# A change to a kernel

A Trainium2 kernel in raw Bass. Each change is traced through the code before it is run; then its result is given, and at the end why.

## The inputs

The reference program's inputs, by name, type and shape:

~~~text
x: float32 [2, 1024, 256]
cond_1024: float32 [2, 256]
L0_cond_weight: float32 [1, 256, 256, 1]
L0_ffn_weight: float32 [256, 256]
L0_ffn_aux_weight1: float32 [256, 256]
L0_ffn_aux_weight2: float32 [256, 256]
L0_ffn_bias: float32 [256]
L1_cond_Wq1: float32 [256, 256]
L1_cond_bq1: float32 [256]
L1_cond_Wq2: float32 [256, 256]
L1_cond_bq2: float32 [256]
L1_cond_Wk1: float32 [256, 256]
L1_cond_bk1: float32 [256]
L1_cond_Wk2: float32 [256, 256]
L1_cond_bk2: float32 [256]
L1_cond_Wv: float32 [512, 256]
L1_cond_bv: float32 [256]
L1_cond_alpha: float32 []
L1_ffn_clip_x: float32 [1]
L1_ffn_clip_down: float32 [1]
L1_ffn_w_gate: float32 [704, 256]
L1_ffn_w_up: float32 [704, 256]
L1_ffn_w_down: float32 [256, 704]
~~~

## The kernel

This version passes the check below. Parts that the changes do not touch are left out, as marked.

~~~python
import math
from contextlib import ExitStack
import concourse.bass as bass
from concourse import mybir
P = 128
B, L, D, I = 2, 1024, 256, 704
DC = D // P
NQ = L // D
TOK = B * L
NT = TOK // P
TPB = L // P
HALF = 512
NH = TOK // HALF
NG = NH
IF = I // P
IREST = I - IF * P
IC = IF + 1
QMAX = 127.0
MAGIC = 1.5 * 2.0 ** 23
MIX_SCALE = 1.0 / math.sqrt(D)
ATT_SCALE = 1.0 / math.sqrt(D)
F32 = mybir.dt.float32
F32R = mybir.dt.float32r
BF16 = mybir.dt.bfloat16
ALU = mybir.AluOpType
ACT = mybir.ActivationFunctionType
X_AXIS = mybir.AxisListType.X
R_MAX = bass.bass_isa.ReduceOp.max
# ... lines 29 to 45 left out
def build_block(nc, x, cond, mix_w, l0_w, l0_a1, l0_a2, l0_bias, wq1, bq1, wq2, bq2, wk1, bk1, wk2, bk2,
# ... lines 47 to 49 left out
    def misc_reads(item):
        return sum(i[0] not in ("query", "value", "rank") for i in misc_order[:misc_at[item] + 1])
    units = [(i, tp * L) for tp in range(B) for i in range(IF)] + [(IF, 0)]
    NU = len(units)
    POOL_UNITS = [1, 3, 5, 7, 9]
    ROWS_FIRST = 4
    WARM0 = 30
    AHEAD = 1
    def units_upto(u, on_pool):
        return sum((v in POOL_UNITS) == on_pool for v in range(u + 1))
    def sums(u):
        return 3 if u == 0 else 2 * (u + 1)
# ... lines 62 to 70 left out
    def upto(piece, stage, engine):
        return sum(q[stage] == engine for q in pieces[:pieces.index(piece) + 1])
    with ExitStack() as ctx:
        def sb(name, shape, dt, scope=ctx):
            return scope.enter_context(nc.sbuf_tensor(name, shape, dt))
        def sem(name):
            return ctx.enter_context(nc.semaphore(name))
        ident = sb("ident", [P, P], F32)
        identb = sb("identb", [P, P], BF16)
        ones = sb("ones", [P, P], F32)
# ... lines 81 to 86 left out
        VW = D + 2
# ... lines 88 to 102 left out
        gus = sb("gus", [P, 12], F32)
        x1T = sb("x1T", [P, NH, DC, HALF], F32)
        with ExitStack() as scope:
            xn = sb("xn", [P, B, DC, NQ * D], F32, scope)
        with ExitStack() as scope:
            yst = sb("yst", [P, NH, DC, HALF], F32, scope)
        prob = sb("prob", [P, 2, L], F32)
        pth = sb("pth", [P, 2, TPB, P], F32R)
# ... lines 111 to 114 left out
        with ExitStack() as scope:
            wl = sb("wl", [P, DC, D], F32, scope)
            wmix = sb("wmix", [P, B, DC, D], F32, scope)
            wf = sb("wf", [P, DC, D], F32, scope)
            a1 = sb("a1", [P, DC, D], F32, scope)
            a2 = sb("a2", [P, DC, D], F32, scope)
            wq2s = sb("wq2s", [P, DC, D], F32, scope)
            wk2s = sb("wk2s", [P, DC, D], F32, scope)
            wq1s = sb("wq1s", [P, DC, D], F32, scope)
            wk1s = sb("wk1s", [P, DC, D], F32, scope)
        a1T, wfT = x1T[:, NH - 1, :, 0:D], x1T[:, NH - 1, :, D:2 * D]
        a12 = a1
        wqT, wkT = wf, wl
        with ExitStack() as scope:
            wgn = sb("wgn", [P, IC, D], F32, scope)
            wun = sb("wun", [P, IC, D], F32, scope)
            wdn = sb("wdn", [P, DC, I], F32, scope)
            w8g = sb("w8g", [P, IC * D], BF16, scope)
        w8 = [w8g] + [wgn[:, k * IC // 2:(k + 1) * IC // 2, :].bitcast(BF16).rearrange("p a b -> p (a b)")
                      for k in range(2)]
        sb("hold_weights", [P, 2 * IC * D + DC * I + IC * D // 2], F32)
        with ExitStack() as scope:
            xh = sb("xh", [P, B, DC, NQ * D], F32R, scope)
            xl = sb("xl", [P, B, DC, NQ * D], F32R, scope)
            x1h = sb("x1h", [P, B, DC, L], F32R, scope)
            x1l = sb("x1l", [P, B, DC, L], F32R, scope)
            vh = sb("vh", [P, NT, D], F32R, scope)
            vl = sb("vl", [P, NT, D], F32R, scope)
            with ExitStack() as inner:
                wTh = sb("wTh", [P, B, DC, D], F32R, inner)
                wTl = sb("wTl", [P, B, DC, D], F32R, inner)
                mh = sb("mh", [P, DC, D], F32R, inner)
                ml = sb("ml", [P, DC, D], F32R, inner)
            with ExitStack() as inner:
                ptl = sb("ptl", [P, 2, TPB, P], F32R, inner)
        with ExitStack() as scope:
            hid = sb("hid", [P, IF, TOK], F32, scope)
            hidr = sb("hidr", [P, L], F32, scope)
            hq = sb("hq", [P, IF, TOK], BF16, scope)
            hqr = sb("hqr", [P, L], BF16, scope)
            xq = sb("xq", [P, DC, TOK], BF16, scope)
            sil = sb("sil", [P, 4, L], F32, scope)
            upc = sb("upc", [P, 2, L], F32, scope)
        ps = ctx.enter_context(nc.psum_tensor("ps", [P, 8, HALF], F32))
        MISC = 7
        own_bank = {("out", NT - 1): 6, ("down", 0): 4, ("down", 1): 5, ("up", 1): 7}
        def attended(j):
            return ps[:, 6, (j % 2) * D:(j % 2 + 1) * D] if j < NT - 1 else ps[:, 3, 0:D]
        def probT_bank(j, a):
            return a + (4 if j < NT - 1 else 0)
        EARLY_V = 12
        cs = {}
        at = 0
        for name, n in (("ss", 4), ("s2", 4), ("rt", 4), ("r0", 4), ("t0", 4), ("dn", 4), ("ucol", 2), ("wbcol", 2),
                        ("q1", 4), ("prod", 4), ("bb", 2), ("bb0", 1), ("za", 2), ("zn", 2), ("ea", 2), ("se", 2),
                        ("re", 2), ("nap", 2), ("coef", 2), ("xs", 8), ("xsum", 4), ("vx", 4), ("vc", 4),
                        ("rcol", 4), ("ew", 2), ("sg", 2), ("sg127", 2), ("mx", 2), ("m2", 2), ("nb", 2), ("ls", 4),
                        ("rl", 2), ("am", 1), ("ama", 1), ("sx", 1), ("ix", 1), ("hm", 1), ("hma", 1), ("hs", 1),
                        ("ih", 1), ("dsc", 2), ("junk", 1)):
            cs[name] = (at, n)
            at += n
        assert at <= 160
        def col(name, i=0, n=1):
            a = cs[name][0] + i
            return small[:, a:a + n]
        def flat(t):
            return t.rearrange("p a b -> p (a b)")
        ld_rows, ld_scal, ld_y, ld_mix = sem("ld_rows"), sem("ld_scal"), sem("ld_y"), sem("ld_mix")
        ld_x = [[sem(f"ld_x{b}{c}") for c in range(DC)] for b in range(B)]
        ld_a1, ld_a2, ld_wf = sem("ld_a1"), sem("ld_a2"), sem("ld_wf")
        ld_qk, ld_v, ld_q1, ld_ffn = sem("ld_qk"), sem("ld_v"), sem("ld_q1"), sem("ld_ffn")
        zeroed, ident_ready, ones_ready = sem("zeroed"), sem("ident_ready"), sem("ones_ready")
        rowsT_ps, cols_ready = sem("rowsT_ps"), sem("cols_ready")
        v_ready, ss_ready, s2_ready, rt_ready, w_ready = (sem("v_ready"), sem("ss_ready"), sem("s2_ready"),
                                                          sem("rt_ready"), sem("w_ready"))
        wT_ps, wTh_ready, wTl_ready = sem("wT_ps"), sem("wTh_ready"), sem("wTl_ready")
        xh_ready, xl_ready, xl1_ready = sem("xh_ready"), sem("xl_ready"), sem("xl1_ready")
        foldT_ps, a1T_ready, wfT_ready, a12_ps, a12_ready = (sem("foldT_ps"), sem("a1T_ready"), sem("wfT_ready"),
                                                            sem("a12_ps"), sem("a12_ready"))
        m_ps, mh_ready, ml_ready = sem("m_ps"), sem("mh_ready"), sem("ml_ready")
        qkT_ps, wqT_ready, wkT_ready, g_ps = sem("qkT_ps"), sem("wqT_ready"), sem("wkT_ready"), sem("g_ps")
        gh_ready, gl_ready = sem("gh_ready"), sem("gl_ready")
        vec_ps, vec_ready, a1dot_ps = sem("vec_ps"), sem("vec_ready"), sem("a1dot_ps")
        za_ready, ea_ready = sem("za_ready"), sem("ea_ready")
        wv_ready = sem("wv_ready")
        ct_ps, cth_ready, ctl_ready = sem("ct_ps"), sem("cth_ready"), sem("ctl_ready")
        xT_ps, h_ps, tanh_ready = sem("xT_ps"), sem("h_ps"), sem("tanh_ready")
        x1T_ready, x1h_ready, x1l_ready = sem("x1T_ready"), sem("x1h_ready"), sem("x1l_ready")
        q0_ps = sem("q0_ps")
        qh_ready, ql_ready = sem("qh_ready"), sem("ql_ready")
        v_ps, vh_ready, vl_ready = sem("v_ps"), sem("vh_ready"), sem("vl_ready")
        vxc_ready, rcol_ready = sem("vxc_ready"), sem("rcol_ready")
        misc_ps, misc_used = sem("misc_ps"), sem("misc_used")
        s_ps, nb_ready, p_ready = sem("s_ps"), sem("nb_ready"), sem("p_ready")
        t_ps, pth_ready, ptl_ready = sem("t_ps"), sem("pth_ready"), sem("ptl_ready")
        o_ps, o_ready = sem("o_ps"), sem("o_ready")
        sige_ready = sem("sige_ready")
        winv_ready, w8_ready = sem("winv_ready"), sem("w8_ready")
        pool_step, dve_step = sem("pool_step"), sem("dve_step")
        am_ready, ama_ready = sem("am_ready"), sem("ama_ready")
        scales_ready, xclip_ready = sem("scales_ready"), sem("xclip_ready")
        x0scaled_ready = sem("x0scaled_ready")
        ix_ready, xscaled_ready = sem("ix_ready"), sem("xscaled_ready")
        xq_ready, xq1_ready = sem("xq_ready"), sem("xq1_ready")
        gate_ps, up_ps, sil_ready, upc_ready = sem("gate_ps"), sem("up_ps"), sem("sil_ready"), sem("upc_ready")
        hid_dve, hid_pool = sem("hid_dve"), sem("hid_pool")
        hm_ready, hma_ready, ih_ready = sem("hm_ready"), sem("hma_ready"), sem("ih_ready")
        last_y_ready = sem("last_y_ready")
        scaled = {e: sem(f"scaled_{e}") for e in ("act", "pool")}
        clipped = {e: sem(f"clipped_{e}") for e in ("act", "pool")}
        hq_ready = {e: sem(f"hq_ready_{e}") for e in ("act", "pool")}
        yT_ps, yT_ready, y_ps, y_ready, stored = (sem("yT_ps"), sem("yT_ready"), sem("y_ps"), sem("y_ready"),
                                                  sem("stored"))
        def blocks(bank):
            return ps[:, bank, :].rearrange("p (c n) -> p c n", c=DC)
        def square(w):
            return w.rearrange("(c p) n -> p c n", p=P)
        def x_rows(b, c):
            return x[b].rearrange("(c p q) f -> c p (q f)", p=P, q=NQ)[c]
        def half(n):
            return slice((n % 2) * HALF, (n % 2 + 1) * HALF)
        def hidden(u):
            i, t = units[u]
            return hid[:, i, t:t + L] if i < IF else hidr[:]
        def piece_of(full, short, piece):
            n, i, count = piece[:3]
            s = slice(n * HALF, (n + 1) * HALF)
            return full[:, i:i + count, s] if i < IF else short[:, s]
        def multiplied(u):
            pool_has_it = u in POOL_UNITS
            return hid_pool if pool_has_it else hid_dve, units_upto(u, pool_has_it) + (not pool_has_it)
        block = ctx.enter_context(nc.Block())
        @block.sync
        def _(sp):
            sp.dma_start(wl[:], mix_w.rearrange("a (c p) n z -> p (a c) (n z)", p=P)).then_inc(ld_mix, 16)
            sp.dma_start(xn[:, 0, 0, :], x_rows(0, 0)).then_inc(ld_x[0][0], 16)
            sp.dma_start(a1[:], square(l0_a1)).then_inc(ld_a1, 16)
            sp.dma_start(wf[:], square(l0_w)).then_inc(ld_wf, 16)
            sp.dma_start(a2[:], square(l0_a2)).then_inc(ld_a2, 16)
            sp.dma_start(wq2s[:], square(wq2)).then_inc(ld_qk, 16)
            sp.dma_start(wk2s[:], square(wk2)).then_inc(ld_qk, 16)
            for c in range(DC):
                sp.dma_start(xn[:, 1, c, :], x_rows(1, c)).then_inc(ld_x[1][c], 16)
            sp.dma_start(wq1s[:], square(wq1)).then_inc(ld_q1, 16)
            sp.dma_start(wk1s[:], square(wk1)).then_inc(ld_q1, 16)
            sp.dma_start(wvf[:], wv.rearrange("(c p) n -> p c n", p=P)).then_inc(ld_v, 16)
            sp.wait_ge(g_ps, 1)
            sp.wait_ge(vec_ps, 1)
            for w, wn in ((w_gate, wgn), (w_up, wun)):
                sp.dma_start(wn[:, 0:IF, :], w[0:IF * P, :].rearrange("(c p) n -> p c n", p=P)).then_inc(ld_ffn, 16)
                for side in range(2):
                    sp.dma_start(wn[side * IREST:(side + 1) * IREST, IF, :], w[IF * P:I, :]).then_inc(ld_ffn, 16)
            sp.dma_start(wdn[:], w_down.rearrange("(c p) n -> p c n", p=P)).then_inc(ld_ffn, 16)
            for n in range(NH):
                b, q0 = n // 2, 2 * (n % 2)
                for oc in range(DC):
                    if n * DC + oc + 1 < NH * DC:
                        sp.wait_ge(y_ready, n * DC + oc + 1)
                    else:
                        sp.wait_ge(last_y_ready, 1)
                    sp.dma_start(out[b].rearrange("(c p q) f -> c p (q f)", p=P, q=NQ)[oc][:, q0 * D:(q0 + 2) * D],
                                 yst[:, n, oc, :]).then_inc(stored, 16)
            sp.wait_ge(stored, 16 * NH * DC)
        @block.scalar
        def _(act):
            act.dma_start(ybc[:], cond.partition_broadcast(P)).then_inc(ld_y, 16)
            act.dma_start(xn[:, 0, 1, :], x_rows(0, 1)).then_inc(ld_x[0][1], 16)
            act.wait_ge(ones_ready, 1)
            act.activation(col("junk"), ones[:, 0:1], ACT.Sqrt)
            def copy(dst, src, ready):
                act.activation(dst, src, ACT.Copy).then_inc(ready, 1)
            def row_norms():
                for k in range(0, B * DC, 2):
                    act.wait_ge(v_ready, k + 1)
                    act.activation(outT[:, 0, k * D:(k + 1) * D], wmix[:, k // DC, k % DC, :], ACT.Square,
                                   accum_out=col("ss", k)).then_inc(ss_ready, 1)
                act.wait_ge(s2_ready, 1)
                act.activation(col("rt", 0, 4), col("s2", 0, 4), ACT.Sqrt).then_inc(rt_ready, 1)
            def x_hi(b, c):
                act.wait_ge(ld_x[b][c], 16)
                copy(xh[:, b, c, :], xn[:, b, c, :], xh_ready)
            def mixT_hi(b):
                act.wait_ge(wT_ps, b + 1)
                copy(wTh[:, b], ps[:, 4 + b, :], wTh_ready)
            def mixed_hi(n):
                for c in range(DC):
                    act.wait_ge(ct_ps, n * DC + c + 1)
                    copy(cth[:, n % 2, c, :], ps[:, c, :], cth_ready)
            def layer0_out(n):
                for c in range(DC):
                    act.wait_ge(h_ps, n * DC + c + 1)
                    act.activation(x1T[:, n, c, :], ps[:, 2 + c, :], ACT.Tanh,
                                   bias=cols[:, C_BIAS + c:C_BIAS + c + 1]).then_inc(tanh_ready, 1)
                for c in range(DC):
                    act.wait_ge(x1T_ready, n * DC + c + 1)
                    copy(x1h[:, n // 2, c, half(n)], x1T[:, n, c, :], x1h_ready)
            row_norms()
            x_hi(0, 0)
            x_hi(0, 1)
            act.wait_ge(foldT_ps, 1)
            copy(a1T, blocks(6), a1T_ready)
            mixT_hi(0)
            mixT_hi(1)
            act.wait_ge(a12_ps, 1)
            copy(a12[:], blocks(2), a12_ready)
            x_hi(1, 0)
            mixed_hi(0)
# ... lines 322 to 324 left out
            act.wait_ge(m_ps, 1)
            copy(mh[:], blocks(3), mh_ready)
            act.wait_ge(qkT_ps, 1)
            copy(wqT[:], blocks(6), wqT_ready)
            layer0_out(0)
            act.wait_ge(g_ps, 1)
            copy(gh[:], ps[:, 6, :], gh_ready)
            mixed_hi(2)
            act.wait_ge(za_ready, 3)
# ... lines 334 to 340 left out
            for c in range(DC):
                copy(wvh[:, c, 0:D], wvf[:, DC + c, :], wv_ready)
            def query_hi(g, c, src):
                act.activation(xh[:, g // 2, c, half(g)], src, ACT.Identity, bias=col("ucol", c)).then_inc(qh_ready, 1)
# ... lines 345 to 349 left out
            def value_hi(v, bank):
                copy(vh[:, v, :], ps[:, bank, 0:D], vh_ready)
            def softmax(j):
                act.wait_ge(nb_ready, j + 1)
                if j >= 2:
                    act.wait_ge(t_ps, 2 * (j - 1))
                if j >= 4:
                    act.wait_ge(o_ready, j - 3)
                act.activation(prob[:, j % 2, :], ps[:, 2 * (j % 2):2 * (j % 2) + 2, :], ACT.Exp,
                               bias=col("nb", j % 2), scale=ATT_SCALE,
                               accum_out=col("ls", j % 4)).then_inc(p_ready, 1)
            def probT_hi(j):
                for a in range(2):
                    act.wait_ge(t_ps, 2 * j + a + 1)
                    if j >= 2:
                        act.wait_ge(o_ps, j - 1)
                    copy(pth[:, j % 2, a * 4:(a + 1) * 4, :], ps[:, probT_bank(j, a), :], pth_ready)
            def out_hi(j):
                act.wait_ge(misc_ps, misc_at[("out", j)] + 1)
                act.wait_ge(rcol_ready, DC)
                for c in range(DC):
                    ins = act.activation(outT[:, c, j * P:(j + 1) * P], ps[:, own_bank.get(("out", j), MISC), c * P:(c + 1) * P], ACT.Identity,
                                         bias=col("rcol", c * B + j // TPB))
                ins.then_inc(misc_used, 1)
# ... lines 374 to 405 left out
            probT_hi(NT - 2)
            probT_hi(NT - 1)
            out_hi(NT - 3)
            act.activation(col("junk"), ones[:, 0:1], ACT.Silu)
            for item in misc_order[misc_at[("out", NT - 2)]:]:
                if item[0] == "out":
                    out_hi(item[1])
                else:
                    extra_read(item)
            def round_off(dst, src, clipped, count, ready):
                act.wait_ge(clipped, count)
                act.activation(dst, src, ACT.Identity, bias=-MAGIC).then_inc(ready, 1)
            def x_round(n):
                for c in range(DC):
                    s = slice(n * HALF, (n + 1) * HALF)
                    round_off(xq[:, c, s], outT[:, c, s], xclip_ready, n * DC + c + 1, xq_ready)
            act.wait_ge(ix_ready, 1)
            t = outT[:, 1, 0:HALF]
            act.activation(t, t, ACT.Identity, scale=col("ix"), bias=MAGIC).then_inc(x0scaled_ready, 1)
            x_round(0)
            x_round(1)
            act.wait_ge(scales_ready, 1)
            def silu(u, s=slice(0, L)):
                act.activation(sil[:, u % 4, s], flat(ps[:, 4 * (u % 2):4 * (u % 2) + 2, :])[:, s], ACT.Silu,
                               scale=gus[:, units[u][0]:units[u][0] + 1]).then_inc(sil_ready, 1)
            def up_copy(u):
                m, up_row = units_upto(u, True) - 1, IC + units[u][0]
                act.wait_ge(up_ps, sums(u))
                if m >= 2:
                    act.wait_ge(hid_pool, m - 1)
                act.activation(upc[:, m % 2, :], flat(ps[:, 4 * (u % 2) + 2:4 * (u % 2) + 4, :]), ACT.Copy,
                               scale=gus[:, up_row:up_row + 1]).then_inc(upc_ready, 1)
            for u in range(NU):
                if u == 0:
                    for a in range(2):
                        act.wait_ge(gate_ps, (1, sums(0))[a])
                        silu(0, slice(a * HALF, (a + 1) * HALF))
                    continue
                act.wait_ge(gate_ps, sums(u))
                if u >= 4:
                    act.wait_ge(*multiplied(u - 4))
                silu(u)
                if u - AHEAD in POOL_UNITS:
                    up_copy(u - AHEAD)
            def rows_out(n, ocs=range(DC)):
                for oc in ocs:
                    act.wait_ge(y_ps, n * DC + oc + 1)
                    copy(yst[:, n, oc, :], ps[:, 4 + 2 * (n % 2) + oc, :], y_ready)
            act.wait_ge(ih_ready, 1)
            for what, n in piece_turns:
                for q in [q for q in pieces if q[0] == n]:
                    t = piece_of(hid, hidr, q)
                    if what == "scale" and q[3] == "act":
                        act.activation(t, t, ACT.Identity, scale=col("ih"), bias=MAGIC).then_inc(scaled["act"], 1)
                    if what == "convert" and q[4] == "act":
                        round_off(piece_of(hq, hqr, q), t, clipped["act"], upto(q, 4, "act"), hq_ready["act"])
            for n in range(NH - 1):
                rows_out(n)
            rows_out(NH - 1, [0])
        @block.vector
        def _(dve):
            steps = [0]
            def link(ins):
                steps[0] += 1
                ins.then_inc(dve_step, 1)
                dve.wait_ge(dve_step, steps[0])
            def low(dst, src, hi, ready):
                dve.tensor_tensor(dst, src, hi.bitcast(F32), ALU.subtract).then_inc(ready, 1)
            dve.memset(ones[:], 1.0).then_inc(ones_ready, 1)
            dve.wait_ge(ld_y, 16)
            dve.wait_ge(ld_mix, 16)
            for k in range(B * DC):
                dve.tensor_tensor(wmix[:, k // DC, k % DC, :], wl[:, k % DC, :], ybc[:, k // DC, :],
                                  ALU.mult).then_inc(v_ready, 1)
            for k in range(1, B * DC, 2):
                dve.wait_ge(v_ready, B * DC)
                w = wmix[:, k // DC, k % DC, :]
                dve.scalar_tensor_tensor(out=outT[:, 0, k * D:(k + 1) * D], in0=w, scalar=1.0, in1=w, op0=ALU.mult,
                                         op1=ALU.mult, accum_out=col("ss", k)).then_inc(ss_ready, 1)
            dve.wait_ge(ss_ready, B * DC)
            dve.tensor_scalar(col("s2", 0, 4), col("ss", 0, 4), MIX_SCALE * MIX_SCALE, 1e-8, ALU.mult,
                              ALU.add).then_inc(s2_ready, 1)
            dve.wait_ge(rt_ready, 1)
            link(dve.reciprocal(col("r0", 0, 4), col("rt", 0, 4)))
            link(dve.tensor_tensor(col("t0", 0, 4), col("r0", 0, 4), col("r0", 0, 4), ALU.mult))
            link(dve.tensor_tensor(col("t0", 0, 4), col("t0", 0, 4), col("s2", 0, 4), ALU.mult))
            link(dve.tensor_scalar(col("t0", 0, 4), col("t0", 0, 4), -0.5 * MIX_SCALE, 1.5 * MIX_SCALE, ALU.mult,
                                   ALU.add))
            link(dve.tensor_tensor(col("dn", 0, 4), col("r0", 0, 4), col("t0", 0, 4), ALU.mult))
            for k in range(B * DC):
                w = wmix[:, k // DC, k % DC, :]
                dve.tensor_scalar(w, w, col("dn", k), None, ALU.mult).then_inc(w_ready, 1)
            dve.wait_ge(xh_ready, 2)
            low(xl[:, 0, 1, :], xn[:, 0, 1, :], xh[:, 0, 1, :], xl_ready)
            for b in range(B):
                dve.wait_ge(wTh_ready, b + 1)
                low(flat(wTl[:, b]), ps[:, 4 + b, :], flat(wTh[:, b]), wTl_ready)
                if b == 0:
                    dve.wait_ge(foldT_ps, 2)
                    dve.tensor_copy(wfT, blocks(7)).then_inc(wfT_ready, 1)
            def mixed_lo(n):
                for c in range(DC):
                    dve.wait_ge(cth_ready, n * DC + c + 1)
                    low(ctl[:, n % 2, c, :], ps[:, c, :], cth[:, n % 2, c, :], ctl_ready)
            def layer0_add(n):
                for c in range(DC):
                    dve.wait_ge(xT_ps, n * DC + c + 1)
                    dve.wait_ge(tanh_ready, n * DC + c + 1)
                    t = x1T[:, n, c, :]
                    dve.scalar_tensor_tensor(out=t, in0=ps[:, 4 + c, :], scalar=1.0, in1=t, op0=ALU.mult,
                                             op1=ALU.add, accum_out=col("xs", n * DC + c)).then_inc(x1T_ready, 1)
# ... lines 517 to 556 left out
            def broadcast_softmax():
                dve.wait_ge(ea_ready, B)
                link(dve.tensor_scalar(col("se", 0, 2), col("ea", 0, 2), float(L), None, ALU.mult))
                link(dve.reciprocal(col("re", 0, 2), col("se", 0, 2)))
                link(dve.tensor_tensor(col("re", 0, 2), col("re", 0, 2), col("ea", 0, 2), ALU.mult))
                dve.wait_ge(ld_scal, 48)
                link(dve.tensor_scalar(col("nap", 0, 2), col("re", 0, 2), scal[:, 0:1], -1.0, ALU.mult, ALU.mult))
                link(dve.tensor_scalar(col("coef", 0, 2), col("nap", 0, 2), float(L), 1.0, ALU.mult, ALU.add))
                dve.wait_ge(sige_ready, 1)
                link(dve.tensor_scalar(col("sg", 0, 2), col("ew", 0, 2), 1.0, None, ALU.add))
                link(dve.reciprocal(col("sg", 0, 2), col("sg", 0, 2)))
                link(dve.tensor_scalar(col("sg127", 0, 2), col("sg", 0, 2), 1.0 / QMAX, None, ALU.mult))
            def rank_one_vectors():
                xs = col("xs", 0, 8).rearrange("p (b h c) -> p b h c", b=B, h=2)
                link(dve.tensor_tensor(col("xsum", 0, 4).rearrange("p (b c) -> p b c", b=B), xs[:, :, 0, :],
                                       xs[:, :, 1, :], ALU.add))
                for b in range(B):
                    into = [col(v, 0, 4).rearrange("p (c b) -> p c b", b=B)[:, :, b] for v in ("vx", "vc")]
                    dve.tensor_scalar(into[0], col("xsum", b * DC, DC), col("nap", b), None,
                                      ALU.mult).then_inc(vxc_ready, 1)
                    dve.tensor_scalar(into[1], cols[:, C_COND + b * DC:C_COND + (b + 1) * DC], col("coef", b), None,
                                      ALU.mult).then_inc(vxc_ready, 1)
            def query_lo(g, c, src):
                dve.wait_ge(qh_ready, g * DC + c + 1)
                dve.scalar_tensor_tensor(out=xl[:, g // 2, c, half(g)], in0=src, scalar=col("ucol", c),
                                         in1=xh[:, g // 2, c, half(g)].bitcast(F32), op0=ALU.add,
                                         op1=ALU.subtract).then_inc(ql_ready, 1)
# ... lines 584 to 588 left out
            def value_lo(v, bank):
                dve.wait_ge(vh_ready, v + 1)
                dve.tensor_scalar(tcol[:, v:v + 1], ps[:, bank, D:D + 1], col("bb0"), None, ALU.add)
                low(vl[:, v, :], ps[:, bank, 0:D], vh[:, v, :], vl_ready)
            def row_max(j):
                dve.wait_ge(s_ps, j + 1)
                if j >= 2:
                    dve.wait_ge(p_ready, j - 1)
                link(dve.tensor_reduce(col("mx", j % 2), flat(ps[:, 2 * (j % 2):2 * (j % 2) + 2, :]), X_AXIS, ALU.max))
                link(dve.tensor_tensor(col("m2", j % 2), col("mx", j % 2), tcol[:, j:j + 1], ALU.add))
                dve.tensor_scalar(col("nb", j % 2), col("m2", j % 2), tcol[:, j:j + 1], -ATT_SCALE, ALU.subtract,
                                  ALU.mult).then_inc(nb_ready, 1)
            def probT_lo(j):
                for a in range(2):
                    dve.wait_ge(pth_ready, 2 * j + a + 1)
                    low(flat(ptl[:, j % 2, a * 4:(a + 1) * 4, :]), ps[:, probT_bank(j, a), :],
                        flat(pth[:, j % 2, a * 4:(a + 1) * 4, :]), ptl_ready)
            def attention_out(j):
                dve.wait_ge(p_ready, j + 1)
                link(dve.reciprocal(col("rl", j % 2), col("ls", j % 4)))
                dve.wait_ge(o_ps, j + 1)
                if j >= 2:
                    dve.wait_ge(misc_ps, misc_at[("out", j - 2)] + 1)
                dve.tensor_scalar(on_s[:, j % 2, :], attended(j), col("rl", j % 2), None,
                                  ALU.mult).then_inc(o_ready, 1)
            def out_max(j):
                dve.wait_ge(misc_used, misc_reads(("out", j)))
                dve.tensor_reduce(amax[:, j:j + 1], outT[:, :, j * P:(j + 1) * P], mybir.AxisListType.XY, ALU.max,
                                  apply_absolute_value=True).then_inc(am_ready, 1)
            def ffn_weight_scales(k, part):
                dve.wait_ge(ld_ffn, 16 * 7)
                wn, at_col, n = ((wgn, 0, IC // 2), (wun, IC, IC // 2), (wdn, 2 * IC, DC // 2))[k]
                s = slice(at_col + part * n, at_col + (part + 1) * n)
                link(dve.tensor_reduce(wmax[:, s], wn[:, part * n:(part + 1) * n, :], X_AXIS, ALU.max,
                                       apply_absolute_value=True))
                link(dve.tensor_scalar(wsc[:, s], wmax[:, s], 1.0 / QMAX, None, ALU.mult))
                dve.reciprocal(winv[:, s], wsc[:, s]).then_inc(winv_ready, 1)
# ... lines 626 to 641 left out
                def extra_lo(item):
                    dve.wait_ge(misc_ps, misc_at[item] + 1)
                    if item[0] == "query":
                        query_lo(item[1], item[2], ps[:, MISC, :])
                    else:
                        value_lo(item[1], MISC)
# ... lines 648 to 673 left out
            def x_quantise(n):
                for c in range(DC):
                    t = outT[:, c, n * HALF:(n + 1) * HALF]
                    if n == 0 and c == 1:
                        dve.wait_ge(x0scaled_ready, 1)
                    elif n < 2:
                        link(dve.tensor_scalar(t, t, col("ix"), MAGIC, ALU.mult, ALU.add))
                    else:
                        dve.wait_ge(xscaled_ready, (n - 2) * DC + c + 1)
                    dve.tensor_scalar(t, t, MAGIC + QMAX, MAGIC - QMAX - 1.0, ALU.min, ALU.max).then_inc(xclip_ready, 1)
            x_quantise(0)
            dve.tensor_scalar(gus[:], wsc[:, 0:12], col("sx"), None, ALU.mult).then_inc(scales_ready, 1)
            for n in range(1, NH):
                x_quantise(n)
            dve.wait_ge(scales_ready, 1)
            def multiply(u, s=slice(0, L)):
                i, k = units[u][0], u % 2
                dve.scalar_tensor_tensor(out=hidden(u)[:, s], in0=flat(ps[:, 4 * k + 2:4 * k + 4, :])[:, s],
                                         scalar=gus[:, IC + i:IC + i + 1], in1=sil[:, u % 4, s], op0=ALU.mult,
                                         op1=ALU.mult).then_inc(hid_dve, 1)
            def hidden_max(u):
                dve.tensor_reduce(hmax[:, u:u + 1], hidden(u), X_AXIS, ALU.max,
                                  apply_absolute_value=True).then_inc(hm_ready, 1)
            due = []
            for u in range(NU):
                if u in POOL_UNITS:
                    due.append(u)
                    continue
                if u == 0:
                    for a in range(2):
                        dve.wait_ge(sil_ready, a + 1)
                        dve.wait_ge(up_ps, (1, sums(0))[a])
                        multiply(0, slice(a * HALF, (a + 1) * HALF))
                else:
                    dve.wait_ge(sil_ready, u + 2)
                    dve.wait_ge(up_ps, sums(u))
                    multiply(u)
                for v in [u] + [v for v in due if v <= u - 1]:
                    dve.wait_ge(*multiplied(v))
                    hidden_max(v)
                due = [v for v in due if v > u - 1]
            for v in due:
                dve.wait_ge(*multiplied(v))
                hidden_max(v)
            dve.wait_ge(hm_ready, NU)
            dve.tensor_reduce(col("hm"), hmax[:], X_AXIS, ALU.max).then_inc(hm_ready, 1)
            dve.wait_ge(hma_ready, 1)
            link(dve.tensor_scalar(col("hs"), col("hma"), col("sg127", 1), None, ALU.mult))
            dve.reciprocal(col("ih"), col("hs")).then_inc(ih_ready, 1)
            dve.wait_ge(ih_ready, 1)
            def down_out(n):
                for c in range(DC):
                    dve.wait_ge(yT_ps, n * DC + c + 1)
                    t = x1T[:, n, c, :]
                    dve.scalar_tensor_tensor(out=t, in0=ps[:, 2 * (n % 2) + c, :], scalar=col("dsc", c), in1=t,
                                             op0=ALU.mult, op1=ALU.add).then_inc(yT_ready, 1)
            for n in range(NH):
                for q in pieces:
                    if q[0] != n:
                        continue
                    t = piece_of(hid, hidr, q)
                    if q[3] == "dve":
                        link(dve.tensor_scalar(t, t, col("ih"), MAGIC, ALU.mult, ALU.add))
                    else:
                        dve.wait_ge(scaled[q[3]], upto(q, 3, q[3]))
                    dve.tensor_scalar(t, t, MAGIC + QMAX, MAGIC - QMAX - 1.0, ALU.min,
                                      ALU.max).then_inc(clipped[q[4]], 1)
                if n == 0:
                    link(dve.tensor_scalar(col("dsc", 0, 2), wsc[:, 12:14], col("hs"), None, ALU.mult))
                if n >= 1:
                    down_out(n - 1)
            down_out(NH - 1)
            dve.wait_ge(y_ps, NH * DC)
            dve.tensor_copy(yst[:, NH - 1, DC - 1, :], ps[:, 4 + 2 * ((NH - 1) % 2) + DC - 1, :]).then_inc(last_y_ready, 1)
        @block.gpsimd
        def _(pool):
            pool.memset(ident[:], 0.0).then_inc(zeroed, 1)
            pool.wait_ge(zeroed, 1)
            pool.affine_select(out=ident[:], in_=ident[:], compare_op=ALU.not_equal, fill=1.0, base=0,
                               pattern=[[-1, P]], channel_multiplier=1).then_inc(ident_ready, 1)
            pool.wait_ge(ident_ready, 1)
            pool.tensor_copy(identb[:], ident[:]).then_inc(ident_ready, 1)
            vectors = [(0, cond.rearrange("b (c p) -> (b c) p", p=P))]
            vectors += [(at_row, v.rearrange("(c p) -> c p", p=P)) for at_row, v in
                        ((C_BIAS, l0_bias), (C_BQ1, bq1), (C_BK1, bk1), (C_BQ2, bq2), (C_BK2, bk2), (C_BV, bv))]
            def x_lo(b, c, ready):
                pool.wait_ge(xh_ready, DC * b + c + 1)
                pool.tensor_tensor(xl[:, b, c, :], xn[:, b, c, :], xh[:, b, c, :].bitcast(F32),
                                   ALU.subtract).then_inc(ready, 1)
            for m, (at_row, v) in enumerate(vectors):
                if m == ROWS_FIRST:
                    x_lo(0, 0, xl1_ready)
                pool.dma_start(rows[at_row:at_row + v.shape[0], :], v).then_inc(ld_rows, 16)
            for n, s in enumerate((alpha, clip_x, clip_down)):
                pool.dma_start(scal[:, n:n + 1],
                               s.rearrange("(a b) -> a b", a=1).broadcast_to([P, 1])).then_inc(ld_scal, 16)
            steps = [0]
            def link(ins):
                steps[0] += 1
                ins.then_inc(pool_step, 1)
                pool.wait_ge(pool_step, steps[0])
            def x1_lo(n):
                for c in range(DC):
                    pool.wait_ge(x1h_ready, n * DC + c + 1)
                    pool.tensor_tensor(x1l[:, n // 2, c, half(n)], x1T[:, n, c, :],
                                       x1h[:, n // 2, c, half(n)].bitcast(F32), ALU.subtract).then_inc(x1l_ready, 1)
            for c in range(DC):
                x_lo(1, c, xl1_ready)
            for n in range(NH):
                x1_lo(n)
            for k, wn in enumerate((wgn, wun, wdn)):
                pool.wait_ge(winv_ready, 2 * (k + 1))
                if k == 1:
                    pool.wait_ge(w8_ready, IC)
                for i in range(IC if k < 2 else DC):
                    j = k * IC + i
                    w = wn[:, i, :]
                    link(pool.tensor_scalar(w, w, winv[:, j:j + 1], MAGIC, ALU.mult, ALU.add))
# ... lines 792 to 798 left out
            pool.wait_ge(ix_ready, 1)
            second = [(c, slice(n * HALF, (n + 1) * HALF)) for n in range(2, NH) for c in range(DC)]
            for c, s in second:
                pool.tensor_scalar(outT[:, c, s], outT[:, c, s], col("ix"), MAGIC, ALU.mult,
# ... lines 803 to 824 left out
        def _(pe):
            def square_T(bank, w):
                for i in range(DC):
                    for o in range(DC):
                        last = pe.transpose(ps[:, bank, i * D + o * P:i * D + (o + 1) * P], w[:, o, i * P:(i + 1) * P],
                                            ident[:])
                return last
            def square_mm(bank, aT, b):
                for m in range(DC):
                    for k in range(DC):
                        last = pe.matmul(ps[:, bank, m * D:(m + 1) * D], aT[:, k, m * P:(m + 1) * P], b[:, k, :],
                                         start=(k == 0), stop=(k == DC - 1))
                return last
            def keep_warm(bank, n):
                for _ in range(n):
                    pe.matmul(ps[:, bank, :], identb[:], gateT[:, 0, 0:HALF], start=True, stop=True)
            def three_passes(dst, operands, before=None):
                passes = [p for ah, al, bh, bl in operands for p in ((ah, bh), (ah, bl), (al, bh))]
                for n, (a, b) in enumerate(passes):
                    if before:
                        before(n)
                    last = pe.matmul(dst, a, b, start=(n == 0), stop=(n == len(passes) - 1))
                return last
            def mix(n):
                b, q0 = n // 2, 2 * (n % 2)
                pe.wait_ge(wTl_ready, b + 1)
                if b == 0:
                    pe.wait_ge(xl_ready, 1)
                pe.wait_ge(xl1_ready, DC * b + 1)
                for c in range(DC):
                    if n >= 1:
                        pe.wait_ge(ctl_ready, (n - 1) * DC + c + 1)
                    for k in range(2):
                        f0 = (q0 + k) * D + c * P
                        last = three_passes(ps[:, c, k * D:(k + 1) * D],
                                            [(xh[:, b, i, f0:f0 + P], xl[:, b, i, f0:f0 + P], wTh[:, b, i, :],
                                              wTl[:, b, i, :]) for i in range(DC)])
                    last.then_inc(ct_ps, 1)
            def x_T(n):
                b, q0 = n // 2, 2 * (n % 2)
                for c in range(DC):
                    if n == 0:
# ... lines 867 to 869 left out
                    for k in range(2):
                        for o in range(DC):
                            f0 = (q0 + k) * D + c * P
                            last = pe.transpose(ps[:, 4 + c, k * D + o * P:k * D + (o + 1) * P],
                                                xn[:, b, o, f0:f0 + P], ident[:])
                    last.then_inc(xT_ps, 1)
            def project(n):
                pe.wait_ge(ctl_ready, DC * (n + 1))
                if n == 0:
                    pe.wait_ge(ml_ready, 1)
                for c in range(DC):
                    if n >= 1:
                        pe.wait_ge(tanh_ready, (n - 1) * DC + c + 1)
                    three_passes(ps[:, 2 + c, :], [(mh[:, k, c * P:(c + 1) * P], ml[:, k, c * P:(c + 1) * P],
                                                    cth[:, n % 2, k, :], ctl[:, n % 2, k, :])
                                                   for k in range(DC)]).then_inc(h_ps, 1)
            pe.wait_ge(ident_ready, 1)
            for _ in range(WARM0):
                pe.transpose(ps[:, 0, 0:P], ident[:], ident[:])
            pe.wait_ge(ld_a1, 16)
            square_T(6, a1).then_inc(foldT_ps, 1)
# ... lines 891 to 903 left out
            pe.wait_ge(ld_rows, 16 * 7)
            pe.transpose(ps[:, 6, 0:16], rows[:], ident[0:16, 0:16]).then_inc(rowsT_ps, 1)
            square_mm(3, wfT, a12).then_inc(m_ps, 1)
            pe.wait_ge(ld_qk, 32)
# ... lines 908 to 937 left out
            def query(g, c, bank):
                b = g // 2
                pe.wait_ge(x1l_ready, DC * (g + 1))
                return three_passes(ps[:, bank, :], [(gh[:, k, c * P:(c + 1) * P], gl[:, k, c * P:(c + 1) * P],
                                                      x1h[:, b, k, half(g)], x1l[:, b, k, half(g)])
                                                     for k in range(DC)])
            pe.wait_ge(ctl_ready, DC * NH)
            pe.wait_ge(gl_ready, 1)
            for c in range(DC):
# ... lines 947 to 949 left out
            def value(v, bank):
                b, t = v // TPB, slice((v % TPB) * P, (v % TPB + 1) * P)
                if v % 4 == 0:
                    pe.wait_ge(x1l_ready, DC * (v // 4 + 1))
                return three_passes(ps[:, bank, 0:VW], [(x1h[:, b, k, t], x1l[:, b, k, t], wvh[:, k, :], wvl[:, k, :])
                                                        for k in range(DC)])
            def scores(j):
# ... lines 957 to 960 left out
                if j < 2:
                    pe.wait_ge(tanh_ready, DC * NH)
                else:
                    pe.wait_ge(p_ready, j - 1)
# ... lines 965 to 970 left out
            def prob_T(j):
                pe.wait_ge(p_ready, j + 1)
                for a in range(2):
                    if j == 0:
                        pe.wait_ge(vl_ready, EARLY_V)
                    elif j < NT - 1:
                        pe.wait_ge(ptl_ready, 2 * j + a - 1)
                    for k in range(4):
                        last = pe.transpose(ps[:, probT_bank(j, a), k * P:(k + 1) * P],
                                            prob[:, j % 2, (4 * a + k) * P:(4 * a + k + 1) * P], ident[:])
                    last.then_inc(t_ps, 1)
            def attend(j):
# ... lines 983 to 988 left out
                def before(n):
                    if n == 12:
                        pe.wait_ge(ptl_ready, 2 * j + 2)
# ... lines 992 to 1007 left out
            def out_T(j):
                if ("out", j) not in own_bank:
                    misc_turn(("out", j))
                pe.wait_ge(o_ready, j + 1)
                for c in range(DC):
                    last = pe.transpose(ps[:, own_bank.get(("out", j), MISC), c * P:(c + 1) * P], on_s[:, j % 2, c * P:(c + 1) * P], ident[:])
                last.then_inc(misc_ps, 1)
            def ffn_weight_T(kind, c):
                k = {"gate": 0, "up": 1, "down": 2}[kind]
                pe.wait_ge(w8_ready, {"gate": IC, "up": 2 * IC, "down": 2 * IC + DC}[kind])
                dst = ps[:, own_bank.get((kind, c), MISC), :].bitcast(BF16)
                for i in range(IC):
                    if k < 2:
                        m = P if i < IF else IREST
                        last = pe.transpose(dst[:, i * P:i * P + m], w8[k][0:m, i * D + c * P:i * D + (c + 1) * P],
                                            identb[0:m, 0:m])
                    elif i < IF:
                        last = pe.transpose(dst[:, i * P:(i + 1) * P], w8[k][:, c * I + i * P:c * I + (i + 1) * P],
                                            identb[:])
                    else:
                        pe.transpose(dst[:, i * P:(i + 1) * P], w8[k][:, (c + 1) * I - P:(c + 1) * I], identb[:])
                        last = pe.transpose(dst[0:IREST, i * P:(i + 1) * P], w8[k][:, (c + 1) * I - IREST:(c + 1) * I],
                                            identb[:])
                return last
            def do_extra(item):
                if own_bank.get(item, MISC) == MISC:
                    misc_turn(item)
                if item[0] == "query":
                    last = query(item[1], item[2], MISC)
                elif item[0] == "value":
                    last = value(item[1], MISC)
                elif item[0] == "rank":
                    last = rank_columns()
                else:
                    last = ffn_weight_T(*item)
                last.then_inc(misc_ps, 1)
            for v in range(EARLY_V):
# ... lines 1045 to 1047 left out
                if v == 2:
                    pe.wait_ge(x1T_ready, DC * NH)
                if v in (4, 8):
                    scores(v // 4 - 1)
# ... lines 1052 to 1054 left out
            def rank_columns():
                pe.wait_ge(vxc_ready, 2 * B)
                for m in range(DC):
                    for k in range(DC):
                        for n, (w, v) in enumerate(((wvf[:, DC + k, :], "vx"), (wvf[:, k, :], "vc"))):
                            last = pe.matmul(ps[:, MISC, 2 * m:2 * m + 2], w[:, m * P:(m + 1) * P], col(v, k * B, B),
                                             start=(k == 0 and n == 0), stop=(k == DC - 1 and n == 1))
                return last
# ... lines 1063 to 1096 left out
            def up_read(u):
                return (upc_ready, units_upto(u, True)) if u in POOL_UNITS else multiplied(u)
# ... lines 1099 to 1105 left out
            def gate(u):
                pe.wait_ge(sil_ready, u)
                for a in range(2):
                    ffn_half(u, 0, a)
            gate(2)
            for u in range(2, NU):
                if u + 1 < NU:
                    gate(u + 1)
                pe.wait_ge(*up_read(u - 2))
                for a in range(2):
                    ffn_half(u, 1, a)
            pe.wait_ge(sil_ready, NU)
            keep_warm(4, 36)
            def down(n):
                b = n // 2
                if n == 0:
                    pe.wait_ge(*up_read(NU - 1))
                def product(i, c):
                    dst = ps[:, 2 * (n % 2) + c, :]
                    if i < IF:
                        return pe.matmul(dst, downT[:, i, c * P:(c + 1) * P], hq[:, i, n * HALF:(n + 1) * HALF],
                                         start=(i == 0), stop=False)
                    side = slice(b * IREST, (b + 1) * IREST)
                    return pe.matmul(dst, downT[side, IF, c * P:(c + 1) * P], hqr[side, half(n)], start=False,
                                     stop=True).then_inc(yT_ps, 1)
                def piece_ready(i):
                    q = [q for q in pieces if q[:2] == (n, i)]
                    if q:
                        pe.wait_ge(hq_ready[q[0][4]], upto(q[0], 4, q[0][4]))
                if n == 0:
                    for i in range(IC):
                        piece_ready(i)
                        for c in range(DC):
                            product(i, c)
                else:
                    for c in range(DC):
                        if n >= 2:
                            pe.wait_ge(yT_ready, (n - 2) * DC + c + 1)
                        for i in range(IC):
                            if c == 0:
                                piece_ready(i)
                            product(i, c)
            def rows_back(n):
                pe.wait_ge(yT_ready, DC * (n + 1))
                for oc in range(DC):
                    if n >= 2:
                        pe.wait_ge(y_ready, (n - 2) * DC + oc + 1)
                    for k in range(2):
                        for c in range(DC):
                            s = k * D + oc * P
                            last = pe.transpose(ps[:, 4 + 2 * (n % 2) + oc, k * D + c * P:k * D + (c + 1) * P],
                                                x1T[:, n, c, s:s + P], ident[:])
                    last.then_inc(y_ps, 1)
            down(0)
            down(1)
            rows_back(0)
            down(2)
            rows_back(1)
            down(3)
            rows_back(2)
            rows_back(3)
INPUTS = ["x", "cond_1024", "L0_cond_weight", "L0_ffn_weight", "L0_ffn_aux_weight1", "L0_ffn_aux_weight2",
          "L0_ffn_bias", "L1_cond_Wq1", "L1_cond_bq1", "L1_cond_Wq2", "L1_cond_bq2", "L1_cond_Wk1", "L1_cond_bk1",
          "L1_cond_Wk2", "L1_cond_bk2", "L1_cond_Wv", "L1_cond_bv", "L1_cond_alpha", "L1_ffn_clip_x",
          "L1_ffn_clip_down", "L1_ffn_w_gate", "L1_ffn_w_up", "L1_ffn_w_down"]
def kernel(**inputs):
    import numpy as np
    import concourse.bacc as bacc
    from concourse.bass_utils import run_bass_kernel_spmd
    nc = bacc.Bacc("TRN2", target_bir_lowering=False, num_devices=1)
    arrays, args = {}, []
    for name in INPUTS:
        a = np.ascontiguousarray(inputs[name])
        if a.ndim == 0:
            a = a.reshape(1)
        arrays[f"in_{name}"] = a
        args.append(nc.dram_tensor(f"in_{name}", a.shape, mybir.dt.from_np(a.dtype), kind="ExternalInput").ap())
    args.append(nc.dram_tensor("result", (B, L, D), F32, kind="ExternalOutput").ap())
    build_block(nc, *args)
    r = run_bass_kernel_spmd(nc, [arrays], core_ids=[0])
    return r.results[0]["result"]
~~~

## The check

Each version is built for the chip and then run in the instruction-level simulator with its race detector on. The run must end, and the outputs must be finite and agree with the reference within bounds. A version can fail by a data race, a semaphore race, a deadlock, NaN or inf, wrong values, a read of memory that it has not written, or a refusal by the build. The simulator fills memory that was never written with NaN and refuses most reads of bytes that still belong to an earlier tile.

## Change 1, to the kernel above

~~~diff
--- before.py
+++ after.py
@@ -156,6 +156,8 @@
             sil = sb("sil", [P, 4, L], F32, scope)
             upc = sb("upc", [P, 2, L], F32, scope)
         ps = ctx.enter_context(nc.psum_tensor("ps", [P, 8, HALF], F32))
+        def last_y(oc, k):
+            return ps[:, oc if k else 4 + 2 * ((NH - 1) % 2) + oc, 0:D]
         MISC = 7
         own_bank = {("out", NT - 1): 6, ("down", 0): 4, ("down", 1): 5, ("up", 1): 7}
         def attended(j):
@@ -219,7 +221,7 @@
         gate_ps, up_ps, sil_ready, upc_ready = sem("gate_ps"), sem("up_ps"), sem("sil_ready"), sem("upc_ready")
         hid_dve, hid_pool = sem("hid_dve"), sem("hid_pool")
         hm_ready, hma_ready, ih_ready = sem("hm_ready"), sem("hma_ready"), sem("ih_ready")
-        last_y_ready = sem("last_y_ready")
+        last_y_ready = [sem(f"last_y_ready{oc}") for oc in range(DC)]
         scaled = {e: sem(f"scaled_{e}") for e in ("act", "pool")}
         clipped = {e: sem(f"clipped_{e}") for e in ("act", "pool")}
         hq_ready = {e: sem(f"hq_ready_{e}") for e in ("act", "pool")}
@@ -268,13 +270,16 @@
             for n in range(NH):
                 b, q0 = n // 2, 2 * (n % 2)
                 for oc in range(DC):
-                    if n * DC + oc + 1 < NH * DC:
+                    rows_of = out[b].rearrange("(c p q) f -> c p (q f)", p=P, q=NQ)[oc]
+                    if n < NH - 1:
                         sp.wait_ge(y_ready, n * DC + oc + 1)
-                    else:
-                        sp.wait_ge(last_y_ready, 1)
-                    sp.dma_start(out[b].rearrange("(c p q) f -> c p (q f)", p=P, q=NQ)[oc][:, q0 * D:(q0 + 2) * D],
-                                 yst[:, n, oc, :]).then_inc(stored, 16)
-            sp.wait_ge(stored, 16 * NH * DC)
+                        sp.dma_start(rows_of[:, q0 * D:(q0 + 2) * D], yst[:, n, oc, :]).then_inc(stored, 16)
+                        continue
+                    for k in range(2):
+                        sp.wait_ge(last_y_ready[oc], k + 1)
+                        sp.dma_start(rows_of[:, (q0 + k) * D:(q0 + k + 1) * D],
+                                     yst[:, n, oc, k * D:(k + 1) * D]).then_inc(stored, 16)
+            sp.wait_ge(stored, 16 * ((NH - 1) * DC + 2 * DC))
         @block.scalar
         def _(act):
             act.dma_start(ybc[:], cond.partition_broadcast(P)).then_inc(ld_y, 16)
@@ -447,8 +452,8 @@
                 silu(u)
                 if u - AHEAD in POOL_UNITS:
                     up_copy(u - AHEAD)
-            def rows_out(n, ocs=range(DC)):
-                for oc in ocs:
+            def rows_out(n):
+                for oc in range(DC):
                     act.wait_ge(y_ps, n * DC + oc + 1)
                     copy(yst[:, n, oc, :], ps[:, 4 + 2 * (n % 2) + oc, :], y_ready)
             act.wait_ge(ih_ready, 1)
@@ -461,7 +466,9 @@
                         round_off(piece_of(hq, hqr, q), t, clipped["act"], upto(q, 4, "act"), hq_ready["act"])
             for n in range(NH - 1):
                 rows_out(n)
-            rows_out(NH - 1, [0])
+            for k in range(2):
+                act.wait_ge(y_ps, (NH - 1) * DC + k + 1)
+                copy(yst[:, NH - 1, 0, k * D:(k + 1) * D], last_y(0, k), last_y_ready[0])
         @block.vector
         def _(dve):
             steps = [0]
@@ -743,8 +750,9 @@
                 if n >= 1:
                     down_out(n - 1)
             down_out(NH - 1)
-            dve.wait_ge(y_ps, NH * DC)
-            dve.tensor_copy(yst[:, NH - 1, DC - 1, :], ps[:, 4 + 2 * ((NH - 1) % 2) + DC - 1, :]).then_inc(last_y_ready, 1)
+            for k in range(2):
+                dve.wait_ge(y_ps, (NH - 1) * DC + 2 + k + 1)
+                dve.tensor_copy(yst[:, NH - 1, 1, k * D:(k + 1) * D], last_y(1, k)).then_inc(last_y_ready[1], 1)
         @block.gpsimd
         def _(pool):
             pool.memset(ident[:], 0.0).then_inc(zeroed, 1)
@@ -1151,11 +1159,14 @@
                     if n >= 2:
                         pe.wait_ge(y_ready, (n - 2) * DC + oc + 1)
                     for k in range(2):
+                        dst = last_y(oc, k) if n == NH - 1 else ps[:, 4 + 2 * (n % 2) + oc, k * D:(k + 1) * D]
                         for c in range(DC):
                             s = k * D + oc * P
-                            last = pe.transpose(ps[:, 4 + 2 * (n % 2) + oc, k * D + c * P:k * D + (c + 1) * P],
-                                                x1T[:, n, c, s:s + P], ident[:])
-                    last.then_inc(y_ps, 1)
+                            last = pe.transpose(dst[:, c * P:(c + 1) * P], x1T[:, n, c, s:s + P], ident[:])
+                        if n == NH - 1:
+                            last.then_inc(y_ps, 1)
+                    if n < NH - 1:
+                        last.then_inc(y_ps, 1)
             down(0)
             down(1)
             rows_back(0)
~~~

### Trace

1. Hunks in the diff's order.
- New helper `last_y(oc, k)`: a 256-column PSUM view, in bank 6+oc for k=0 and bank oc for k=1.
- `last_y_ready` becomes a list of DC=2 semaphores.
- SP: block 3's stores become four half-width DMAs, and the final `stored` target changes.
- ACT: `rows_out` loses its `ocs` argument, and the last half-block becomes two copies on `last_y_ready[0]`.
- DVE: the last copy becomes two copies on `last_y_ready[1]`.
- PE: in `rows_back(NH - 1)` the destination is `last_y(oc, k)`, and `y_ps` rises once per (oc, k).

2. Constants. TOK = 2048 and HALF = 512, so NH = 4; DC = 2, D = 256. `4 + 2 * ((NH - 1) % 2) + oc` is 6 or 7. So last_y(0,0) is bank 6, last_y(0,1) bank 0, last_y(1,0) bank 7 and last_y(1,1) bank 1, each at columns 0:256. Each view is [128, 256] fp32, 1 KiB of a 2 KiB bank. `last_y` is defined after `ps` and is only called later, so the name resolves.

3. PE values of `y_ps`. For n = 0, 1, 2 the increment sits after the k loop, under `if n < NH - 1`: one per oc, giving 1 to 6. For n = 3 it sits inside the k loop: (0,0) gives 7, (0,1) gives 8, (1,0) gives 9, (1,1) gives 10. The `last` at each increment is the c=1 transpose. The Trainium skill states that matmuls complete in program order on TensorE, so the c=0 transpose of the same view is also done.

4. Do the consumers wait for matching values? ACT waits `(NH - 1) * DC + k + 1`: 7 then 8, for last_y(0,0) and last_y(0,1). DVE waits `(NH - 1) * DC + 2 + k + 1`: 9 then 10, for last_y(1,0) and last_y(1,1). Each wait names the increment of the view it reads. The old DVE target of 8 is gone, and ACT's `rows_out(0..2)` waits for 1 to 6 as before.

5. Is bank 0 or 1 still in use when PE writes it for k=1? The last writer is `down(2)`, through `ps[:, 2 * (n % 2) + c, :]`, banks 0 and 1. Its reader is `down_out(2)` on DVE, whose increments of `yT_ready` are numbers 5 and 6. `rows_back(3)` opens with `pe.wait_ge(yT_ready, DC * (n + 1))`, a wait for 8, which needs all of `down_out(0)` to `down_out(3)`. Since 8 is the total, no ordering among the increments need be assumed. `down(3)` uses banks 2 and 3. The earlier silu and multiply reads of banks 0 and 1 precede `down(0)`, which already overwrote those banks. That same wait frees both new banks.

6. Are banks 6 and 7 free at n = 3? Their previous contents come from `rows_back(1)`, banks 4+2+oc. PE waits `(n - 2) * DC + oc + 1` = 3 for oc=0 and 4 for oc=1. ACT's `rows_out(1)` makes increments 3 and 4 with its copies of banks 6 and 7. ACT is strict FIFO by the Trainium skill, so the counts mean those copies have completed.

7. Could an engine read collide with a PE write in one bank? After 7, ACT reads bank 6 while PE may write bank 0, then 7, then 1. After 8 ACT reads bank 0 while PE is in 7 or 1. After 9 DVE reads 7 while PE writes 1 and ACT may read 0 or 6. After 10 DVE reads 1. Every view has its own bank, and PE never returns to one. With the old layout both k halves shared one bank, so the separation is necessary; `oc if k else 4 + ...` supplies it.

8. Values. The old destination column was k*D + c*P, with source `x1T[:, n, c, s:s + P]`, s = k*D + oc*P. The new destination is c*P inside last_y(oc, k), copied to `yst[:, 3, oc, k * D:(k + 1) * D]`. For oc=1, k=1, c=1 the source is columns 384:512, and the data lands in yst columns 384:512, identical to before. All 256 columns of each view are written (c=0 covers 0:128, c=1 covers 128:256) before the read. A transpose accumulating onto the stale sums of `down(2)` in bank 0 is the remaining question on values: the call is the same `pe.transpose` that already overwrites used banks with no start flag, for example bank 4 after the `keep_warm(4, 36)` matmuls. That settles the flag question for bank 0.

9. SP. For n = 0..2 it waits `y_ready` for 1 to 6; ACT's `rows_out(0..2)` supplies exactly 6. The seventh increment from the former `rows_out(NH - 1, [0])` has no remaining waiter. For n = 3, oc=0: wait `last_y_ready[0]` for 1, store, wait for 2, store; then `last_y_ready[1]` likewise. Each semaphore has one incrementing engine (ACT for 0, DVE for 1), both strict FIFO, so a value of 1 can only mean k=0. With one shared semaphore two engines could have filled the count, but the list avoids it.

10. DMA shapes. `rows_of` is [128, 1024]. With q0 = 2 the slices are 512:768 and 768:1024, against [128, 256] from yst. Both are plain fp32 copies of 1 KiB rows, and together they cover the old 512:1024. `stored`: 6 full DMAs plus 4 halves is 10, 160 in total; the wait is 16 * (3*2 + 4) = 160. It waits for the full total, so partial DMA increments cannot satisfy it.

11. `yst` storage. Its region is shared with earlier tensors, but yst[3,0] is still written by ACT and yst[3,1] by DVE, after a later or equal `y_ps` point than before. The k halves are disjoint, and each DMA reads only the half it waited for.

12. Hang? `rows_back(3)` needs yT_ready 8 (DVE, from `down(3)`) and y_ready 4 (ACT, from `rows_back(1)`). Neither needs last_y. ACT's last copies come after `rows_out(2)`, which needs `rows_back(2)`, issued earlier on PE. DVE's last copies come after `down_out(3)`. No cycle closes. One added semaphore leaves the printed count near 115, below the 256 on the core, of which some are reserved.

13. Operand legality. ACT Copy and DVE `tensor_copy` both read fp32 PSUM and write SBUF, which both engines may do. `ffn_half`, `attend` and other left-out bodies come earlier, and the verdict does not use them.

14. Weighing. No fault was found. The riskiest new access is PE's write into banks 0 and 1 in `rows_back(3)`; `pe.wait_ge(yT_ready, DC * (n + 1))` orders it after the last read there. The forecast is a pass.

Verdict before the run: it passes the check (chance of passing: 96 in 100).

### Result

The version passed the check.

## Why change 1 passed

A near version failed with a data race:

~~~text
PsumBankConflict: PSUM bank conflict (core 0): Activation READ(ps) and the earlier PE WRITE(ps) both use PSUM bank 6, partitions 0-31, and nothing orders them: the earlier instruction is PE instruction #1412 and engine Activation is only synchronized with PE instructions through #1410.
Prior Instruction I-3190 :  PE Matmult out=[dt.float32@ps_set+3456:[[4096, 128], [1, 128]]] in=[dt.float32@ident_set:[[128, 128], [1, 128]], dt.float32@x1T_set+3840:[[4096, 128], [1, 128]]] start_tensor_calc=True stop_tensor_calc=True is_transpose=True tile_size=(128, 128) tile_position=(0, 0)  update:S[y_ps]++1
[cut]
~~~

From that version to this one:

~~~diff
--- before.py
+++ after.py
@@ -157,5 +157,6 @@
             upc = sb("upc", [P, 2, L], F32, scope)
         ps = ctx.enter_context(nc.psum_tensor("ps", [P, 8, HALF], F32))
-        LAST_Y = 4 + 2 * ((NH - 1) % 2)
+        def last_y(oc, k):
+            return ps[:, oc if k else 4 + 2 * ((NH - 1) % 2) + oc, 0:D]
         MISC = 7
         own_bank = {("out", NT - 1): 6, ("down", 0): 4, ("down", 1): 5, ("up", 1): 7}
@@ -468,5 +469,5 @@
             for k in range(2):
                 act.wait_ge(y_ps, (NH - 1) * DC + k + 1)
-                copy(yst[:, NH - 1, 0, k * D:(k + 1) * D], ps[:, LAST_Y, k * D:(k + 1) * D], last_y_ready[0])
+                copy(yst[:, NH - 1, 0, k * D:(k + 1) * D], last_y(0, k), last_y_ready[0])
         @block.vector
         def _(dve):
@@ -752,6 +753,5 @@
             for k in range(2):
                 dve.wait_ge(y_ps, (NH - 1) * DC + 2 + k + 1)
-                dve.tensor_copy(yst[:, NH - 1, 1, k * D:(k + 1) * D],
-                                ps[:, LAST_Y + 1, k * D:(k + 1) * D]).then_inc(last_y_ready[1], 1)
+                dve.tensor_copy(yst[:, NH - 1, 1, k * D:(k + 1) * D], last_y(1, k)).then_inc(last_y_ready[1], 1)
         @block.gpsimd
         def _(pool):
@@ -1160,8 +1160,8 @@
                         pe.wait_ge(y_ready, (n - 2) * DC + oc + 1)
                     for k in range(2):
+                        dst = last_y(oc, k) if n == NH - 1 else ps[:, 4 + 2 * (n % 2) + oc, k * D:(k + 1) * D]
                         for c in range(DC):
                             s = k * D + oc * P
-                            last = pe.transpose(ps[:, 4 + 2 * (n % 2) + oc, k * D + c * P:k * D + (c + 1) * P],
-                                                x1T[:, n, c, s:s + P], ident[:])
+                            last = pe.transpose(dst[:, c * P:(c + 1) * P], x1T[:, n, c, s:s + P], ident[:])
                         if n == NH - 1:
                             last.then_inc(y_ps, 1)
~~~

The change lets ACT and DVE copy the first half of the final rows while PE is still transposing the second half. It could most easily have broken by putting both halves in one PSUM bank. `y_ps` at 7 shows only that half k=0 of oc=0 is finished; PE then goes straight to k=1 with no wait in between.

The line that keeps it right is `return ps[:, oc if k else 4 + 2 * ((NH - 1) % 2) + oc, 0:D]`. It sends (0,0), (0,1), (1,0), (1,1) to banks 6, 0, 7, 1.

The near version waited for the same counts but kept both halves in bank `LAST_Y` = 6 (7 for oc=1). Its message names PE instruction #1412, writing at element 3456 = 6·512 + 384 from `x1T` offset 3840: n=3, oc=0, k=1, c=1. ACT was synchronized only through #1410, so its read is likely the k=0 copy after the wait for 7. The columns were disjoint; the bank was not. The Trainium skill states the rule: two engines must not access one bank × quadrant at once, whatever the address.

Borrowing banks 0 and 1 is safe because `pe.wait_ge(yT_ready, DC * (n + 1))` waits for 8 at n=3, after `down_out(2)` has read them.

On a chip. No chip run of this version is shown, and a pass in the simulator leaves that open.

The trace in hindsight. Steps 5 and 7 decided it: separate banks for concurrent halves, and banks 0 and 1 free before PE writes them.

Step 11 is false: "after a later or equal `y_ps` point than before". Old 7 meant both halves of oc=0 were transposed; new 7 means only k=0. Old 8 meant all of oc=1; new 9 means its k=0 half. Both first copies may therefore start earlier. `yst` stays safe towards its stores for the other reason that step gives: each DMA reads only the half it waited for. Towards `xn`, whose space it takes, it stays safe because the printed reads of `xn` feed the `x1T` that `rows_back(3)` transposes.

Step 5 is false in a detail: `multiply` reads `ps[:, 4 * k + 2:4 * k + 4, :]`, banks 2 and 3 or 6 and 7, so of the two only `silu` read banks 0 and 1. The verdict does not change.

Step 8's "with no start flag" holds for the call's arguments only: the message shows the transpose issued with `start_tensor_calc=True`. Its conclusion, that the stale sums of bank 0 are overwritten, agrees with the pass in the simulator. No verdict rested on left-out lines.

To carry over. When a PSUM result is split so that one engine reads the first part while PE still writes the next, check that the parts lie in different banks (or at least different quadrants), not merely different columns, and that any borrowed bank's last reader is waited for.
